# A change to a kernel

A Trainium2 kernel in raw Bass. Each change is traced through the code before it is run; then its result is given, and at the end why.

## The inputs

From the reference program:

~~~python
kernel_name = 'mk_recurrent_d2_jaxref_r4_d6d27f'
~~~

The reference program's inputs, by name, type and shape:

~~~text
L0_attn_x: float32 [4, 1024, 256]
L0_attn_proj_mat: float32 [16, 128]
L0_attn_wq: float32 [256, 256]
L0_attn_bq: float32 [256]
L0_attn_wk: float32 [256, 256]
L0_attn_bk: float32 [256]
L0_attn_wv: float32 [256, 256]
L0_attn_bv: float32 [256]
L0_attn_wo: float32 [256, 256]
L0_attn_bo: float32 [256]
L0_attn_ln1_g: float32 [256]
L0_attn_ln1_b: float32 [256]
L0_attn_w1: float32 [256, 1024]
L0_attn_b1: float32 [1024]
L0_attn_w2: float32 [1024, 256]
L0_attn_b2: float32 [256]
L0_attn_ln2_g: float32 [256]
L0_attn_ln2_b: float32 [256]
L0_ffn_W_r: float32 [256, 256]
L0_ffn_W_k: float32 [256, 256]
L0_ffn_W_v: float32 [256, 256]
L0_ffn_mu_r: float32 [256]
L0_ffn_mu_k: float32 [256]
L1_attn_W_in: float32 [1024, 256]
L1_attn_conv_w: float32 [512, 4]
L1_attn_conv_b: float32 [512]
L1_attn_W_xproj: float32 [48, 512]
L1_attn_W_dt: float32 [512, 16]
L1_attn_b_dt: float32 [512]
L1_attn_A_log: float32 [512, 16]
L1_attn_D_skip: float32 [512]
L1_attn_W_out: float32 [256, 512]
L1_ffn_gate_W: float32 [256, 8]
L1_ffn_gate_b: float32 [8]
L1_ffn_W1: float32 [8, 256, 512]
L1_ffn_b1: float32 [8, 512]
L1_ffn_W2: float32 [8, 512, 256]
L1_ffn_b2: float32 [8, 256]
L1_ffn_ln_gamma: float32 [256]
L1_ffn_ln_beta: float32 [256]
~~~

## The kernel

This version passes the check below. Parts that the changes do not touch are left out, as marked.

~~~python
import numpy as np
from contextlib import ExitStack
import concourse.bass as bass
from concourse import mybir
F32 = mybir.dt.float32
BF16 = mybir.dt.bfloat16
I32 = mybir.dt.int32
ALU = mybir.AluOpType
ACT = mybir.ActivationFunctionType
AX = mybir.AxisListType
B, L, D = 4, 1024, 256
P = 128
TB = L // P
NT = B * TB
KD = D // P
CH = 512
NC_ = L // CH
EPS = 1e-5
H, DH, M = 16, 16, 128
FF = 1024
MF = FF // P
ROUND = 1.5 * 2.0 ** 23
TURN = float(np.nextafter(np.float32(2 * np.pi), np.float32(0)))
RSQRT_SEED = float(0x5F3759DF)
E, HE = 8, 512
# ... lines 26 to 31 stand in the diff
    for s, job in enumerate(FEATURES):
        jobs.append(job)
        if s in AMID:
            jobs.append(AMID[s])
    jobs += [("wo", i) for i in range(2)] + [("vv", i) for i in range(2)] + [("xf", c) for c in range(NC_)]
    return jobs + [j for c in range(NC_) for j in [("h", c, q) for q in range(MF // 2)] + [("w2", c)]]
def sequence():
    seq = [(0, j) for j in PRE]
    for b in range(B):
        seq += [(b, j) for j in body()]
        n = [(b + 1, j) for j in PRE] if b + 1 < B else []
# ... lines 43 to 47 left out
def phase_a(nc, g):
    at, use, taken = {}, {}, [0, 0, 0]
    for i, job in enumerate(SEQ):
        at[job] = i
        taken[i % 3] += 1
        use[job] = taken[i % 3]
    ctx = ExitStack()
    with ctx:
        def sb(name, shape, dt=F32):
            return ctx.enter_context(nc.sbuf_tensor(name, shape, dt))
        def sem(name):
            return ctx.enter_context(nc.semaphore(name))
# ... lines 60 to 64 left out
        prj = sb("prj", [P, M])
        prl = sb("prl", [P, M])
        prs = sb("prs", [P, 3, M], BF16)
        projS = sb("projS", [P, M], BF16)
        cols = sb("cols", [P, 8, KD])
        b1c = sb("b1c", [P, MF])
        omu = sb("omu", [P, 2, KD])
        ident = sb("ident_a", [P, P])
        halfpi = sb("halfpi", [P, 1])
        rnd = sb("rnd", [P, 1])
        bias = sb("bias", [P, 3, D])
        gateb = sb("gateb", [E, 1])
        xin = sb("xin", [P, TB, D])
        xres = sb("xres", [P, TB, D])
        xn = sb("xn_a", [P, TB, D])
        xh = sb("xh", [P, TB, D])
        s1 = sb("s1", [P, TB, D])
        st = sb("st_a", [P, TB, 6])
        mv = sb("mv_a", [P, TB, 2])
        rs = sb("rs_a", [P, 4, TB])
        spare = sb("spare_a", [P, 1])
        xnT = sb("xnT_a", [P, KD, 1 + L])
        x2T = sb("x2T", [P, KD, L])
        qkh = sb("qkh", [P, MF, CH])
# ... lines 89 to 96 stand in the diff
        xr = sb("xr", [P, KD, L])
        xk = sb("xk", [P, KD, L])
        kr = sb("kr", [P, KD, L])
        lgT = xr[0:E, 0, :]
        W = [ctx.enter_context(nc.psum_tensor(f"work{i}", [P, 2 * CH], F32)) for i in range(3)]
        kvp = ctx.enter_context(nc.psum_tensor("kvp", [P, CH], F32))
        atp = ctx.enter_context(nc.psum_tensor("atp", [P, CH], F32))
        sums = (kvp, atp)
        w_in = sem("w_in"); id_in = sem("ident_in"); c_in = sem("cols_in"); a_in = sem("attention_w_in"); p_in = sem("p_in")
        vb_ok = sem("v_bias_ok"); xb_ok = sem("x_bias_ok"); sb_ok = sem("s_bias_ok")
        r_ok = sem("r_ok"); vv_ok = sem("vv_ok"); gl_ok = sem("gl_ok")
        proj_in = sem("proj_in"); proj_split = sem("proj_split"); prep = sem("prep")
        xin_in = sem("xin_in"); xres_in = sem("xres_in"); stored = sem("stored")
        full = [sem(f"full{i}") for i in range(3)]
        dve = sem("dve_chain")
        xn_ok = sem("xn_ok"); x2_ok = sem("x2_ok"); xh_ok = sem("xh_ok"); s1_ok = sem("s1_ok")
# ... lines 113 to 122 stand in the diff
        for c in range(NC_):
            READ["xf", c] = (tr_ok, 6, c + 5)
            READ["w2", c] = (s1_ok, 4, c + 3)
            READ["xn", c] = (xnT_ok, 2, c + 1)
            for q in range(MF // 2):
                READ["h", c, q] = (h_ok, MF, c * MF // 2 + q + 1)
        for i in range(4):
            READ["t", i] = (tr_ok, 6, i + 1)
        for q, job in enumerate(SPLIT):
            READ[job] = (r1_ok, 4, q + 1)
# ... lines 133 to 139 left out
        for n in range(16):
            READ["kf", n] = (rr_ok, 32, n + 1)
            READ["qf", n] = (rr_ok, 32, n + 17)
        READ["gate",] = (lg_ok, 1, 1)
        READ["gl",] = (gl_ok, 1, 1)
        def slot(b, *job):
            return W[at[b, job] % 3]
        def wait_full(e, b, *job):
            e.wait_ge(full[at[b, job] % 3], use[b, job])
        def wait_slot(e, b, *job):
            if at[b, job] >= 3:
                before, name = SEQ[at[b, job] - 3]
                s, per, k = READ[name]
                e.wait_ge(s, before * per + k)
        with nc.Block() as block:
            @block.sync
            def _(sp):
                def load(dst, src, s=w_in):
                    sp.dma_start(dst, src).then_inc(s, 16)
# ... lines 159 to 162 left out
                with nc.allow_non_contiguous_dma(reason="vectors by channel, once"):
                    for i, n in enumerate(("bq", "bk", "ln1_g", "ln1_b", "ln2_g", "ln2_b", "mu_r", "mu_k")):
                        load(cols[:, i, :], g[n].rearrange("(k p) -> p k", p=P), c_in)
                for t, n in ((wk, "wk"), (wv, "wv"), (wq, "wq")):
                    load(t[:, :, :], matrix(n), a_in)
                for r in range(P // DH):
                    load(prj[DH * r:DH * r + DH, :], g["proj"], p_in)
# ... lines 170 to 172 left out
                for i, n in enumerate(("bv", "bo", "b2")):
                    load(bias[:, i, :], g[n].rearrange("(a n) -> a n", a=1).to_broadcast([P, D]))
                for t, n in ((wo, "wo"), (wr, "W_rT"), (wkk, "W_kT"), (wvv, "W_vT"), (w1, "w1"), (w2, "w2"), (gate_w, "gate_W")):
                    load(t[:, :, :], matrix(n))
                sp.wait_ge(proj_split, 7)
                for i, (p, n) in enumerate(STACK):
                    sp.dma_start(projS[p:p + n, :], prs[p:p + n, i, :]).then_inc(proj_in, 16)
                def parts_out(b, q):
                    sp.wait_ge(lo_ok, b * 4 + q + 1)
                    for hd in range(8):
                        sp.dma_start(g["st_s"][q, hd].rearrange("s c t -> c s t"), parts[DH * hd:DH * hd + DH, q % 2, :, :]).then_inc(part_out[q % 2], 16)
                def unit_in(b, u):
                    if u == 0:
                        sp.wait_ge(part_out[0], (b * 2 + 1) * 128)
                    elif u >= 2:
                        sp.wait_ge(rr_ok, b * 32 + 4 * (u - 2) + 4)
# ... lines 189 to 191 left out
                def batch(b, last):
# ... lines 193 to 195 left out
                    if not last:
                        sp.wait_ge(tr_ok, b * 6 + 4)
# ... lines 198 to 224 left out
            def _(pool):
                nc.gpsimd.memset(halfpi[:, :], float(np.float32(np.pi / 2))).then_inc(prep, 1)
                nc.gpsimd.memset(rnd[:, :], ROUND).then_inc(prep, 1)
                nc.gpsimd.memset(kv[:, :, :, :, :], 0.0).then_inc(prep, 1)
                nc.gpsimd.memset(xnT[:, :, 0:1], 0.0).then_inc(prep, 1)
                def low(b, q):
                    pool.wait_ge(mid_ok, b * 4 + q + 1)
                    nc.gpsimd.tensor_tensor(parts[:, q % 2, 2, :], fc[:, q % 3, :], parts[:, q % 2, 1, :], ALU.subtract).then_inc(lo_ok, 1)
                def add_bias(t, i, n, ok):
                    nc.gpsimd.tensor_tensor(t, t, bias[:, i:i + 1, :].to_broadcast([P, n, D]), ALU.add).then_inc(ok, 1)
                def value_bias(b, i):
                    pool.wait_ge(v_ok, b * 2 + i + 1)
                    add_bias(v[:, 4 * i:4 * i + 4, :], 0, 4, vb_ok)
                def before_features(b):
                    low(b, 0)
                    low(b, 1)
                    value_bias(b, 0)
                    low(b, 2)
                    low(b, 3)
# ... lines 244 to 251 stand in the diff
                    for m in range(KD):
                        nc.gpsimd.tensor_tensor(xk[:, m, :], kr[:, m, :], kr[:, m, :], ALU.mult).then_inc(kact_ok, 1)
                    pool.wait_ge(xh_ok, b * 2 * TB + TB)
                    add_bias(s1[:, :, :], 2, TB, sb_ok)
# ... lines 256 to 262 stand in the diff
                        ready(t)
                    v_.bn_stats(st[:, t, :], src[:, t, :]).then_inc(dve, 1)
                link(TB)
                v_.memset(spare[:, :], 0.0).then_inc(dve, 1)
                for t in range(TB):
                    v_.bn_aggr(mv[:, t, :], st[:, t, :]).then_inc(dve, 1)
                link(TB + 1)
                var, y, y2, h = (rs[:, i, :] for i in range(4))
                v_.tensor_scalar(var, mv[:, :, 1], EPS, None, ALU.add).then_inc(dve, 1)
                link(1)
                v_.tensor_scalar(h.bitcast(I32), var.bitcast(I32), 1, None, ALU.logical_shift_right).then_inc(dve, 1)
                link(1)
                v_.tensor_scalar(y.bitcast(I32), h.bitcast(I32), -1.0, RSQRT_SEED, ALU.mult, ALU.add).then_inc(dve, 1)
                link(1)
                for _ in range(3):
                    v_.tensor_tensor(y2, y, y, ALU.mult).then_inc(dve, 1)
                    link(1)
                    v_.scalar_tensor_tensor(y2, y2, -0.5, var, ALU.mult, ALU.mult).then_inc(dve, 1)
                    link(1)
                    v_.scalar_tensor_tensor(y, y2, 1.5, y, ALU.add, ALU.mult).then_inc(dve, 1)
                    link(1)
            def normalise(v_, dst, src, ok):
                for t in range(TB):
                    v_.tensor_scalar(dst[:, t, :], src[:, t, :], mv[:, t, 0:1], rs[:, 1, t:t + 1],
                                     ALU.subtract, ALU.mult).then_inc(ok, 1)
            @block.vector
            def _(dv):
                v_ = nc.vector
                def prepare():
                    dv.wait_ge(c_in, 16 * 8)
                    v_.tensor_scalar(omu[:, :, :], cols[:, 6:8, :], -1.0, 1.0, ALU.mult, ALU.add).then_inc(proj_split, 1)
                    dv.wait_ge(p_in, 16 * 8)
                    v_.tensor_scalar(prj[:, :], prj[:, :], float(np.float32(1 / (8 * np.pi))), None, ALU.mult).then_inc(proj_split, 1)
                    dv.wait_ge(proj_split, 2)
                    src = prj
                    for i in range(3):
                        v_.tensor_copy(prs[:, i, :], src[:, :]).then_inc(proj_split, 1)
                        if i < 2:
                            dv.wait_ge(proj_split, 2 * i + 3)
                            v_.tensor_tensor(prl[:, :], src[:, :], prs[:, i, :], ALU.subtract).then_inc(proj_split, 1)
                            dv.wait_ge(proj_split, 2 * i + 4)
                            src = prl
                    dv.wait_ge(prep, 4)
                def evac_attention(b, q):
                    dv.wait_ge(feat_used, b * 32 + 16 + (6, 8, 14, 16)[q])
                    v_.tensor_copy(aT[:, q // 2, (q % 2) * CH:(q % 2 + 1) * CH], sums[1 - q % 2][:, :]).then_inc(at_ok, 1)
                four = lambda ap, i: ap[:, 4 * i:4 * i + 4, :].rearrange("p t d -> p (t d)")
                def input_norms(b, link):
                    dv.wait_ge(xin_in, b * 16 + 16)
                    layer_norm_stats(v_, link, xin)
# ... lines 313 to 330 stand in the diff
                    dv.wait_ge(hi_ok, b * 4 + q + 1)
                    if q == 3:
                        dv.wait_ge(lo_ok, b * 4 + 1)
                    v_.scalar_tensor_tensor(fc[:, q % 3, :], slot(b, name, m)[:, :], cols[:, "qk".index(name), m:m + 1], parts[:, q % 2, 0, :],
                                            ALU.add, ALU.subtract).then_inc(r1_ok, 1)
                def batch(b, last):
                    n = [2 * LN_LINKS]
# ... lines 338 to 364 stand in the diff
                            if s == 15:
                                dv.wait_ge(stored, b * 48 + 48)
                            if kind == "r":
# ... lines 368 to 375 stand in the diff
                            i = t // 4
                            wait_full(dv, b, "wo", i)
                            v_.tensor_tensor(four(s1, i), slot(b, "wo", i)[:, :], four(xn, i), ALU.add).then_inc(s1_ok, 1)
                            dv.wait_ge(s1_ok, b * 4 + i + 1)
                    dv.wait_ge(xb_ok, b + 1)
                    layer_norm_stats(v_, link, s1, attended)
                    dv.wait_ge(th_ok, b * 2 + 2)
                    normalise(v_, xh, s1, xh_ok)
                    for i in range(2):
                        dv.wait_ge(vv_ok, b * 2 + i + 1)
                        v_.scalar_tensor_tensor(four(v, i), four(v, i), 1.0, xr[:, i, :], ALU.add, ALU.mult).then_inc(out_ok, 1)
                    if not last:
                        dv.wait_ge(xh_ok, b * 2 * TB + TB)
                        input_norms(b + 1, link)
                        dv.wait_ge(x2_ok, b * TB + 2 * TB)
                    dv.wait_ge(sb_ok, b + 1)
                    for c in range(NC_):
                        wait_full(dv, b, "w2", c)
                        v_.tensor_tensor(four(s1, c), slot(b, "w2", c)[:, :], four(s1, c), ALU.add).then_inc(s1_ok, 1)
                    dv.wait_ge(s1_ok, b * 4 + 4)
                    for i in range(2):
                        dv.wait_ge(g_ok, b * 2 + i + 1)
                        v_.tensor_tensor(four(s1, i), four(s1, i), four(v, i), ALU.mult).then_inc(dve, 1)
                    link(2)
                    dv.wait_ge(xres_in, b * 16 + 16)
                    v_.tensor_tensor(s1[:, :, :], s1[:, :, :], xres[:, :, :], ALU.add).then_inc(x1_ok, 1)
# ... lines 402 to 405 left out
                    layer_norm_stats(v_, link, s1)
# ... lines 407 to 411 left out
                    v_.tensor_copy(g["lg"][:, bass.ds(b * TB, TB), :],
                                   slot(b, "gate")[:, 0:TB * E].rearrange("p (t e) -> p t e", t=TB)).then_inc(lg_ok, 1)
                    assert n[0] == (DVE_LINKS if last else DVE_LINKS + 2 * LN_LINKS)
# ... lines 415 to 426 left out
            def _(ac):
                A = nc.scalar.activation
                four = lambda ap, i: ap[:, 4 * i:4 * i + 4, :].rearrange("p t d -> p (t d)")
                def copy_transposed(b, name, c, dst, ok, **scale):
                    wait_full(ac, b, name, c)
                    for k in range(KD):
                        i = A(dst(k), slot(b, name, c)[:, k * CH:(k + 1) * CH], ACT.Identity, **{n: f(k) for n, f in scale.items()})
# ... lines 434 to 436 left out
                def before_features(b):
                    for i in range(4):
                        c = i % 2
                        if (i < 2) == (b > 0):
                            copy_transposed(b, "t", i, lambda k: x2T[:, k, c * CH:(c + 1) * CH], tr_ok,
                                            scale=lambda k: cols[:, 2, k:k + 1], bias=lambda k: cols[:, 3, k:k + 1])
                        else:
                            copy_transposed(b, "t", i, lambda k: xnT[:, k, 1 + c * CH:1 + (c + 1) * CH], tr_ok)
                    def high(q):
# ... lines 446 to 449 left out
                        A(parts[:, q % 2, 0, :], slot(b, name, m)[:, :], ACT.Identity, bias=cols[:, "qk".index(name), m:m + 1]).then_inc(hi_ok, 1)
                    def middle(q):
                        ac.wait_ge(r1_ok, b * 4 + q + 1)
                        A(parts[:, q % 2, 1, :], fc[:, q % 3, :], ACT.Identity).then_inc(mid_ok, 1)
                    def values(i):
# ... lines 455 to 457 left out
                        A(v[:, 4 * i:4 * i + 4, :].rearrange("p t d -> p (t d)"), slot(b, "v", i)[:, :], ACT.Identity).then_inc(v_ok, 1)
# ... lines 459 to 469 left out
                        logits(b - 1)
                    middle(3)
                    values(1)
                def normed(b):
                    for c in range(NC_):
                        copy_transposed(b, "xn", c, lambda k: kr[:, k, c * CH:(c + 1) * CH], xnT_ok)
                def logits(b):
                    wait_full(ac, b, "gl")
                    A(lgT[:, :], slot(b, "gl")[0:E, :], ACT.Identity, bias=gateb[:, 0:1]).then_inc(gl_ok, 1)
                def batch(b, last):
# ... lines 480 to 495 stand in the diff
                    for i in range(2):
                        wait_full(ac, b, "vv", i)
                        A(xr[:, i, :], slot(b, "vv", i)[:, :], ACT.Identity).then_inc(vv_ok, 1)
                    for c in range(NC_):
                        copy_transposed(b, "xf", c, lambda k: x2T[:, k, c * CH:(c + 1) * CH], tr_ok,
                                        scale=lambda k: cols[:, 4, k:k + 1], bias=lambda k: cols[:, 5, k:k + 1])
                    for c in range(NC_):
                        for q in range(MF // 2):
                            wait_full(ac, b, "h", c, q)
                            if c and not q:
                                wait_full(ac, b, "w2", c - 1)
                            for j in range(2):
                                i = A(qkh[:, 2 * q + j, :], slot(b, "h", c, q)[:, j * CH:(j + 1) * CH], ACT.Relu,
                                      bias=b1c[:, 2 * q + j:2 * q + j + 1])
                            i.then_inc(h_ok, 1)
                        if c == 0:
                            for i in range(2):
                                ac.wait_ge(out_ok, b * 2 + i + 1)
                                A(v[:, 4 * i:4 * i + 4, :], v[:, 4 * i:4 * i + 4, :], ACT.Silu, scale=0.5).then_inc(g_ok, 1)
# ... lines 515 to 523 left out
            def _(pe):
                mm = nc.tensor.matmul
                pe.wait_ge(id_in, 16)
                def done(ins, b, *job):
                    ins.then_inc(full[at[b, job] % 3], 1)
                def transposes(b, name, c, src):
                    i = c % 2
                    wait_slot(pe, b, name, c)
                    for k in range(KD):
                        for t in range(4):
                            ins = nc.tensor.transpose(slot(b, name, c)[:, k * CH + t * P:k * CH + (t + 1) * P],
                                                      src[:, 4 * i + t, k * P:(k + 1) * P], ident[:, :])
                    done(ins, b, name, c)
                def by_channel(b, job, w, x, pieces=range(NC_)):
                    m = job[1]
                    if 0 in pieces:
                        wait_slot(pe, b, *job)
                    for c in pieces:
                        for k in range(KD):
                            i = mm(slot(b, *job)[:, c * CH:(c + 1) * CH], w[:, k, m * P:(m + 1) * P], x[:, k, c * CH:(c + 1) * CH],
                                   start=(k == 0), stop=(k == KD - 1))
                    if NC_ - 1 in pieces:
                        done(i, b, *job)
                def by_token(b, job, x, w, nk=KD, pieces=range(4)):
                    if 0 in pieces:
                        wait_slot(pe, b, *job)
                    for t in pieces:
                        for k in range(nk):
                            i = mm(slot(b, *job)[:, t * D:(t + 1) * D], x(k, t), w[:, k, :], start=(k == 0), stop=(k == nk - 1))
                    if 3 in pieces:
                        done(i, b, *job)
                def tokens_of(x, i):
                    return lambda k, t: x[:, k, (4 * i + t) * P:(4 * i + t + 1) * P]
                def before_features(b):
# ... lines 558 to 566 left out
                    pe.wait_ge(tr_ok, b * 6 + (2 if b else 4))
# ... lines 568 to 583 left out
                def logits(b):
                    wait_slot(pe, b, "gl")
                    pe.wait_ge(xnT_ok, b * 2 + 2)
                    for c in range(NC_):
                        for k in range(KD):
                            i = mm(slot(b, "gl")[0:E, c * CH:(c + 1) * CH], gate_w[:, k, :], kr[:, k, c * CH:(c + 1) * CH],
                                   start=(k == 0), stop=(k == KD - 1))
                    done(i, b, "gl")
                def logits_turned(b):
                    wait_slot(pe, b, "gate")
                    pe.wait_ge(gl_ok, b + 1)
                    for t in range(TB):
                        i = nc.tensor.transpose(slot(b, "gate")[:, t * E:(t + 1) * E], lgT[:, t * P:(t + 1) * P], ident[0:E, 0:E])
                    done(i, b, "gate")
                def batch(b, last):
                    def key_turns(s):
                        u, tp = s // 4, s % 4
                        wait_slot(pe, b, "kf", s)
# ... lines 602 to 605 left out
                        for tt in range(2):
                            for hd in range(4):
                                i, e = divmod(hd, 2)
                                t = 2 * tp + tt
                                at = i * CH + tt * 2 * M + e * M
                                ins = mm(slot(b, "kf", s)[:, at:at + M], stack[:, u % 2, hd, t * P:(t + 1) * P], projS[:, :], start=True, stop=True)
                        done(ins, b, "kf", s)
                    def query_turns(s):
                        u, c, e = 4 + s // 4, s // 2 % 2, s % 2
                        wait_slot(pe, b, "qf", s)
                        if s % 4 == 0:
                            pe.wait_ge(st_in[u % 2], (b * 4 + u // 2 + 1) * 48)
                        for i in range(2):
                            ins = mm(slot(b, "qf", s)[:, i * CH:(i + 1) * CH], projS[:, :], stack[:, u % 2, 2 * i + e, c * CH:(c + 1) * CH],
                                     start=True, stop=True)
                        done(ins, b, "qf", s)
                    def key_sums(s):
                        mt, j, tp = s // 8, s // 4 % 2, s % 4
                        pe.wait_ge(feat_ok, b * 64 + 2 * s + 2)
                        if s in (0, 2):
                            pe.wait_ge(vb_ok, b * 2 + 1 + s // 2)
                        g_ = s // 4
                        if tp == 0 and g_ >= 2:
                            pe.wait_ge(kv_ok, b * 8 + 2 * g_ - 2)
                        for tt in range(2):
                            for i in range(2):
                                for cs, f in enumerate((fs, fc)):
# ... lines 633 to 639 stand in the diff
                        pe.wait_ge(kvs_ok, b * 4 + g_ + 1)
                        for e in range(2):
                            ins = nc.tensor.transpose(sums[g_ % 2][:, (2 + e) * M:(3 + e) * M], kvs[:, e * M:(e + 1) * M], ident[:, :])
                        ins.then_inc(kv_turned, 1)
                    def attend(s):
                        mt, j, c, e = s // 8, s // 4 % 2, s // 2 % 2, s % 2
                        pe.wait_ge(feat_ok, b * 64 + 32 + 2 * s + 2)
                        if s == 0:
                            pe.wait_ge(kv_ok, b * 8 + 8)
                        if s in (8, 10):
                            pe.wait_ge(at_ok, b * 4 + (s - 6) // 2)
# ... lines 651 to 657 stand in the diff
                        kind, i = AMID[s]
                        if kind == "r":
                            if not second:
                                if b == 0:
                                    pe.wait_ge(w_in, 16 * 12)
                                pe.wait_ge(mix_ok, b * 4 + 2)
                            by_token(b, ("r", i), tokens_of(xr, i), wr, pieces=(2, 3) if second else (0, 1))
# ... lines 665 to 682 stand in the diff
                    for i in range(2):
                        by_token(b, ("wo", i), tokens_of(aT, i), wo)
                    pe.wait_ge(kact_ok, b * KD + KD)
                    for i in range(2):
                        by_token(b, ("vv", i), tokens_of(xk, i), wvv)
                    for c in range(NC_):
                        pe.wait_ge(xh_ok, b * 2 * TB + 4 * c + 4)
                        transposes(b, "xf", c, xh)
                    for c in range(NC_):
                        pe.wait_ge(tr_ok, b * 6 + 5 + c)
                        for q in range(MF // 2):
                            wait_slot(pe, b, "h", c, q)
                            for j in range(2):
                                m = 2 * q + j
                                for k in range(KD):
                                    ins = mm(slot(b, "h", c, q)[:, j * CH:(j + 1) * CH], w1[:, k, m * P:(m + 1) * P],
                                             x2T[:, k, c * CH:(c + 1) * CH], start=(k == 0), stop=(k == KD - 1))
                            done(ins, b, "h", c, q)
                        pe.wait_ge(h_ok, b * MF + (c + 1) * MF // 2)
# ... lines 702 to 711 left out
DI, NS, DC, DR = 512, 16, 4, 16
KI = DI // P
STEPS = KI * NS
NBB, NCB, NH, NU = 3, 4, 3, KI + 1
# ... lines 716 to 743 left out
TILES0 = tuple(("conv", m) for m in range(KI)) + tuple(("z", m) for m in range(KI))
# ... lines 745 to 757 left out
def half_jobs():
# ... lines 759 to 761 left out
    for b in range(B):
        for i in range(STEPS):
            job = filler(b, *divmod(i, NS))
            if job and job[4] == PIECES[job[1]] - 1:
                at[job[:4]] = len(at)
# ... lines 767 to 770 left out
GROUP = 3
NR, NF, LAG = 6, 9, 6
ND = E * D // P
def phase_me(nc, g):
    AT = half_jobs()
    with ExitStack() as ctx:
        def sb(name, shape, dt=F32):
            return ctx.enter_context(nc.sbuf_tensor(name, shape, dt))
        def sem(name):
            return ctx.enter_context(nc.semaphore(name))
# ... lines 781 to 858 left out
        X = [Q[2][:, i, :] for i in range(2)]
        R0, R1 = Q[3][:, 0, :], Q[3][:, 1, :]
        w_ok = sem("m_w_in"); prep = sem("m_prep"); diag_ok = sem("m_diag"); a_ok = sem("m_a_ok"); x_in = sem("m_x_in")
        bc_st = sem("m_bc_stored"); stored = sem("m_stored")
        b_in = [sem(f"m_b_in{i}") for i in range(NBB)]
        c_in = [sem(f"m_c_in{i}") for i in range(NCB)]
        x_full = sem("m_x_full"); x_read = sem("m_x_read")
        sig_ok = sem("m_sig_ok"); silu_ok = sem("m_silu_ok"); soft_ok = sem("m_soft_ok"); dt_ok = sem("m_dt_ok"); du_ok = sem("m_du_ok")
        dA_ok = sem("m_dA_ok"); dB_ok = sem("m_dB_ok")
        h_ok = sem("m_h_ok"); pr_ok = sem("m_pr_ok"); y_full = sem("m_y_full"); yg_ok = sem("m_yg_ok")
        cst = sem("e_const"); rt = sem("e_route"); rt_pe = sem("e_route_pe"); rt_act = sem("e_route_act"); rt_ok = sem("e_route_ok")
        pads = sem("e_pads"); sc = sem("e_scattered"); ext_in = sem("e_ext_in"); bs = sem("e_bias_split"); b3_in = sem("e_bias_in")
        e_in = sem("e_small_in"); w1_in = sem("e_w1_in"); w2_in = sem("e_w2_in"); b2_in = sem("e_b2_in")
        r_in = [sem(f"e_row_in{i}") for i in range(NR)]; mx_in = [sem(f"e_mx_in{i}") for i in range(4)]
        t1 = sem("e_t1"); t1c = sem("e_t1c"); m1 = sem("e_m1"); m1c = sem("e_m1c")
        t2 = sem("e_t2"); t2c = sem("e_t2c"); m2 = sem("e_m2"); m2c = sem("e_m2c")
        row_ok = sem("e_row_ok"); r1_out = [sem(f"e_r1_out{i}") for i in range(3)]
        ln = sem("e_ln"); fn = sem("e_fn"); sl = sem("e_silu"); fin = sem("e_fin"); og_out = [sem(f"e_og_out{i}") for i in range(NF)]; f_out = sem("e_out")
# ... lines 877 to 882 left out
        with nc.Block() as block:
            @block.sync
            def _(sp):
                def load(dst, src):
                    sp.dma_start(dst, src).then_inc(w_ok, 16)
# ... lines 888 to 966 left out
            def _(pool):
# ... lines 968 to 985 left out
                def silu(b, kind, m):
                    q = tile_at(b, kind, m)
                    dst = (u if kind == "conv" else zs)[:, (b * KI + m) % NU, :]
                    pool.wait_ge(sig_ok, 3 * q + 3)
                    nc.gpsimd.tensor_tensor(dst, dst, sig[:, q % 2, :], ALU.mult).then_inc(silu_ok, 1)
                def rate(t):
                    pool.wait_ge(soft_ok, 2 * t + 2)
                    nc.gpsimd.tensor_tensor(dt[:, t % 2, :], dt[:, t % 2, :], soft[:, :], ALU.add).then_inc(dt_ok, 1)
                def times_c(b, i):
# ... lines 995 to 998 left out
                    pool.wait_ge(h_ok, n + 1)
                    nc.gpsimd.tensor_tensor(pr[:, n % NH, :], h[:, n % NH, :], cb[:, n % NCB, :], ALU.mult).then_inc(pr_ok, 1)
# ... lines 1001 to 1052 left out
                def index(r, n, i):
                    return bass.IndirectOffsetOnAxis(ap=ext[:, r, n, i:i + 1], axis=0)
                for n in range(NTILE):
# ... lines 1056 to 1058 left out
                    nc.gpsimd.indirect_dma_start(rr[:, n % NR, 0:D], None, g["xn1_s"].rearrange("b n d -> (b n) d"), index(0, n, 0)).then_inc(r_in[n % NR], 16)
# ... lines 1060 to 1063 left out
                def second_rows(n):
# ... lines 1065 to 1067 left out
                    nc.gpsimd.indirect_dma_start(rr[:, n % NR, :], None, g["r1_s"], index(1, n, 0)).then_inc(r_in[n % NR], 16)
                def last_rows(n):
                    if n >= 4:
                        pool.wait_ge(fin, 2 * (n - 4) + 2)
                    nc.gpsimd.indirect_dma_start(mx[:, n % 4, :], None, g["mx_s"], index(1, n, 1)).then_inc(mx_in[n % 4], 16)
                def finished(n):
                    pool.wait_ge(fin, 2 * n + 2)
                    nc.gpsimd.indirect_dma_start(g["og_s"], index(1, n, 2), f[:, n % NF, :], None).then_inc(og_out[n % NF], 16)
# ... lines 1076 to 1083 left out
            def _(ac):
                A = nc.scalar.activation
# ... lines 1086 to 1088 left out
                A(acol[:, :, :], acol[:, :, :], ACT.Exp).then_inc(a_ok, 1)
                ac.wait_ge(a_ok, 2)
                def evacuate(b, kind, m, c):
# ... lines 1092 to 1095 left out
                    if kind == "x":
                        if m >= 2 or b:
                            ac.wait_ge(x_full, AT[b - (m < 2), "conv", (m - 2) % KI, 1] + 1)
                        A(xi[:, m % 2, DC - 1 + c * CH:DC - 1 + (c + 1) * CH], src[:, :], ACT.Identity).then_inc(x_read, 1)
                    elif kind == "conv":
# ... lines 1101 to 1103 left out
                        A(half(u[:, t % NU, :], c), src[:, :], ACT.Identity, bias=vecs[:, 0, m:m + 1]).then_inc(x_read, 1)
                    elif kind == "z":
                        if t >= NU:
                            ac.wait_ge(yg_ok, t - NU + 1)
                        A(half(zs[:, t % NU, :], c), src[:, :], ACT.Identity).then_inc(x_read, 1)
                    elif kind == "bc":
# ... lines 1110 to 1112 left out
                        A(half(bc[:, :], c), src[0:2 * NS, :], ACT.Identity).then_inc(x_read, 1)
                    elif kind == "dt":
# ... lines 1115 to 1120 left out
                        A(half(soft[:, :], c), src[:, :], ACT.Abs).then_inc(x_read, 1)
                    else:
                        if b:
                            ac.wait_ge(stored, 16 * b)
                        A(so[:, 2 * c:2 * c + 2, :].rearrange("p t d -> p (t d)"), src[:, :], ACT.Identity).then_inc(x_read, 1)
                def sigmoid(b, kind, m, link):
# ... lines 1127 to 1129 left out
                    if link == 0:
# ... lines 1131 to 1133 left out
                        A(v, (u if kind == "conv" else zs)[:, t % NU, :], ACT.Exp, scale=-1.0).then_inc(sig_ok, 1)
# ... lines 1135 to 1302 left out
                def hidden_turned(r, n):
# ... lines 1304 to 1308 left out
                    for k in range(HE // P):
                        ins = A(hT[:, q % 2, k * P:(k + 1) * P], pT2[:, q % 2, k * P:(k + 1) * P], ACT.Relu,
                                bias=b1c[:, bass.ds(e * (HE // P) + k, 1)])
# ... lines 1312 to 1330 left out
            def _(dv):
# ... lines 1332 to 1344 left out
                def step(ins):
# ... lines 1346 to 1453 left out
                def link(ins):
                    ins.then_inc(ln, 1)
                    c[0] += 1
                    dv.wait_ge(ln, c[0])
                def fuse(n):
# ... lines 1459 to 1462 left out
                    dst = f[:, n % NF, :]
# ... lines 1464 to 1467 left out
                def normalise(q):
# ... lines 1469 to 1476 left out
                    for i in range(GROUP):
                        dst = f[:, (q * GROUP + i) % NF, :]
# ... lines 1479 to 1481 left out
                    for i in range(GROUP):
                        dst = f[:, (q * GROUP + i) % NF, :]
                        v_.scalar_tensor_tensor(dst, dst, y[:, i:i + 1], gamma[:, 1, :], ALU.mult, ALU.add).then_inc(fn, 1)
                def finish(n):
                    dv.wait_ge(sl, n + 1)
                    dv.wait_ge(mx_in[n % 4], 16 * (n // 4) + 16)
                    dst = f[:, n % NF, :]
# ... lines 1489 to 1502 left out
            def _(pe):
                mm = nc.tensor.matmul
# ... lines 1505 to 1508 left out
                def half_job(b, kind, m, c, piece=0):
                    at = AT[b, kind, m, c]
                    dst = X[at % 2]
                    if piece == 0 and at >= 2:
                        pe.wait_ge(x_read, at - 1)
                    if kind in ("x", "z"):
                        pe.wait_ge(x_in, b * 16 + 16)
                        for k in range(KD):
                            ins = mm(dst[:, :], w_in[:, k, (m + KI * (kind == "z")) * P:(m + KI * (kind == "z") + 1) * P],
                                     half(xT[:, k, :], c), start=(k == 0), stop=(k == KD - 1))
                    elif kind == "conv":
                        pe.wait_ge(x_read, AT[b, "x", m, c] + 1)
                        for k in range(2 * piece, 2 * piece + 2):
                            ins = mm(dst[:, :], tapd[:, m, k, :], xi[:, m % 2, c * CH + k:c * CH + k + CH],
                                     start=(k == 0), stop=(k == DC - 1), skip_group_check=True)
                    elif kind == "bc":
                        pe.wait_ge(silu_ok, tile_at(b, "conv", 3) + 1)
                        for k in range(2 * piece, 2 * piece + 2):
                            ins = mm(dst[0:2 * NS + DR, :], w_bc[:, k, :], half(u[:, (b * KI + k) % NU, :], c),
                                     start=(k == 0), stop=(k == KI - 1), skip_group_check=True)
                    elif kind == "dt":
                        pe.wait_ge(x_read, AT[b, "bc", 0, c] + 1)
                        ins = mm(dst[:, :], w_dt[:, m * P:(m + 1) * P], half(dr[0:DR + 1, :], c), start=True, stop=True)
                    else:
                        pe.wait_ge(yg_ok, b * KI + KI)
                        for k in range(KI):
                            ins = mm(dst[:, piece * D:(piece + 1) * D], yT[:, k, (2 * c + piece) * P:(2 * c + piece + 1) * P], w_out[:, k, :],
# ... lines 1536 to 1547 left out
                def add_state(n):
                    pe.wait_ge(pr_ok, n + 1)
                    for c in range(NC_):
                        ins = mm(half(Y, c), ident[:, :], half(pr[:, n % NH, :], c),
# ... lines 1552 to 1566 left out
                for b in range(B):
                    for i in range(STEPS):
                        n = b * STEPS + i
                        m, s = divmod(i, NS)
                        job = filler(b, m, s)
# ... lines 1572 to 1584 left out
                def turned_in(r, n):
# ... lines 1586 to 1589 left out
                    for k in range(KD):
                        ins = nc.tensor.transpose(pT1[:, q % 2, k * P:(k + 1) * P], rr[:, n % NR, k * P:(k + 1) * P], ident[:, :])
                    ins.then_inc(t1, 1)
                def hidden(r, n):
# ... lines 1594 to 1600 left out
                    for k in range(KD):
                        ins = mm(pM1[:, q % 2, :], xsT[:, q % 2, k * P:(k + 1) * P], e_w1[:, k, bass.ds(e * HE, HE)], start=(k == 0), stop=(k == KD - 1))
                    ins.then_inc(m1, 1)
                def hidden_turned(r, n):
# ... lines 1605 to 1608 left out
                    for k in range(HE // P):
                        ins = nc.tensor.transpose(pT2[:, q % 2, k * P:(k + 1) * P], hs[:, q % 2, k * P:(k + 1) * P], ident[:, :])
                    ins.then_inc(t2, 1)
                def rows_out(r, n):
# ... lines 1613 to 1619 left out
                    for k in range(HE // P):
                        ins = mm(pM2[:, q % 2, 0:D], hT[:, q % 2, k * P:(k + 1) * P], e_w2[:, k, bass.ds(e * D, D)],
                                 start=(k == 0), stop=(k == HE // P - 1 and r == 0))
                    if r:
                        ins = mm(pM2[:, q % 2, 0:D], ones3[:, :], bias3[:, bass.ds(e * D, D)], start=False, stop=True)
# ... lines 1625 to 1669 left out
~~~

## The check

Each version is built for the chip and then run in the instruction-level simulator with its race detector on. The run must end, and the outputs must be finite and agree with the reference within bounds. A version can fail by a data race, a semaphore race, a deadlock, NaN or inf, wrong values, a read of memory that it has not written, or a refusal by the build. The simulator fills memory that was never written with NaN and refuses most reads of bytes that still belong to an earlier tile. The race detector takes semaphore waits and drains, with what follows from them, as order. Queue order serves between TensorE's matmuls and transposes, except in the row-tile case below; on another engine it does not order a compute instruction's write after an earlier compute instruction's read, whatever the distance. It also counts as data races, when nothing orders them, two engines on one PSUM bank and 32-partition quadrant, reads included; two matmuls from different row tiles of one tiling mode into one bank and quadrant; and two Pool instructions in which different Q7 cores both read or both write the same 16 partitions, the cores being counted from each operand's start partition. A wait on an engine's compute instruction covers its earlier compute instructions. Most reads of SBUF or PSUM bytes last written under another tensor's name are refused, padding included.

## Change 1, to the kernel above

~~~diff
--- before.py
+++ after.py
@@ -26,6 +26,12 @@
 FEATURES = [("kf", n) for n in range(16)] + [("qf", n) for n in range(16)]
 AMID = {13: ("r", 0), 17: ("r", 1), 20: ("kk", 0), 26: ("kk", 1)}
 TAKEN = {15: ("r", 0), 19: ("r", 1), 22: ("kk", 0), 28: ("kk", 1)}
+NF_ = 4
+AHEAD = 2
+KLAG = 3
+ACT_ROUNDS = tuple(s for s in range(32) if s not in (3, 5, 8, 10, 12, 14, 17, 20, 22, 25, 27, 29, 31))
+BY_ACT = [sum(s in ACT_ROUNDS for s in range(n)) for n in range(33)]
+BY_DVE = [n - BY_ACT[n] for n in range(33)]
 PRE = [("t", i) for i in range(4)] + [("k", 0), ("k", 1), ("v", 0), ("q", 0), ("q", 1), ("v", 1)]
 def body():
     jobs = []
@@ -89,8 +95,8 @@
         parts = qkh[:, 0:6, :].rearrange("p a t -> p (a t)").bitcast(BF16).rearrange("p (r s t) -> p r s t", r=2, s=3)
         stack = sb("stack", [P, 2, 4, L], BF16)
         v = sb("v", [P, TB, D])
-        fs = sb("fs", [P, 4, 2 * CH])
-        fc = sb("fc", [P, 4, 2 * CH])
+        fs = sb("fs", [P, NF_, 2 * CH])
+        fc = sb("fc", [P, NF_, 2 * CH])
         kvs = sb("kvs", [P, 2 * M])
         kv = sb("kv", [P, H // 2, 2, 2, 2 * DH])
         aT = sb("aT", [P, KD, L])
@@ -113,10 +119,10 @@
         tr_ok = sem("tr_ok"); hi_ok = sem("hi_ok"); r1_ok = sem("r1_ok"); mid_ok = sem("mid_ok"); lo_ok = sem("lo_ok")
         part_out = [sem(f"part_out{i}") for i in range(2)]; st_in = [sem(f"stack_in{i}") for i in range(2)]
         v_ok = sem("v_ok")
-        turns_ok = sem("turns_ok"); rr_ok = sem("rr_ok"); ra_ok = sem("ra_ok")
+        turns_a = sem("turns_by_act"); turns_v = sem("turns_by_dve"); rr_ok = sem("rr_ok"); ra_ok = sem("ra_ok")
         feat_ok = sem("feat_ok"); feat_used = sem("feat_used")
         kv_ok = sem("kv_ok"); kvs_ok = sem("kvs_ok"); kv_turned = sem("kv_turned"); at_ok = sem("at_ok")
-        h_ok = sem("h_ok"); mix_ok = sem("mix_ok"); th_ok = sem("th_ok")
+        h_ok = sem("h_ok"); mix_ok = sem("mix_ok"); part_ok = sem("mix_parts"); th_ok = sem("th_ok")
         kr_ok = sem("kr_ok"); kact_ok = sem("kact_ok"); out_ok = sem("out_ok"); g_ok = sem("g_ok")
         x1_ok = sem("x1_ok"); xnT_ok = sem("xnT_ok"); lg_ok = sem("lg_ok")
         READ = {}
@@ -244,8 +250,23 @@
                     value_bias(b, 1)
                 pool.wait_ge(w_in, 16 * 12)
                 before_features(0)
+                def mixture(b, i):
+                    dst = (xr, xk)[i]
+                    for k in range(KD):
+                        nc.gpsimd.tensor_scalar(dst[:, k, :], xnT[:, k, 0:L], omu[:, i, k:k + 1], None, ALU.mult).then_inc(part_ok, 1)
+                        nc.gpsimd.tensor_scalar(aT[:, k, :], xnT[:, k, 1:L + 1], cols[:, 6 + i, k:k + 1], None, ALU.mult).then_inc(part_ok, 1)
+                    for k in range(KD):
+                        pool.wait_ge(part_ok, (b * 2 + i) * 2 * KD + 2 * k + 2)
+                        nc.gpsimd.tensor_tensor(dst[:, k, :], dst[:, k, :], aT[:, k, :], ALU.add).then_inc(mix_ok, 1)
+                    pool.wait_ge(mix_ok, (b * 2 + i) * KD + KD)
                 for b in range(B):
                     pool.wait_ge(tr_ok, b * 6 + 4)
+                    if b:
+                        pool.wait_ge(lg_ok, b)
+                    else:
+                        pool.wait_ge(proj_split, 1)
+                    mixture(b, 0)
+                    mixture(b, 1)
                     pool.wait_ge(x2_ok, b * TB + TB)
                     add_bias(xn[:, :, :], 1, TB, xb_ok)
                     pool.wait_ge(kr_ok, b * KD + KD)
@@ -256,7 +277,7 @@
                     if b + 1 < B:
                         before_features(b + 1)
             LN_LINKS = 2 * TB + 1 + 3 + 9
-            DVE_LINKS = 4 * LN_LINKS + 2 * KD + 2
+            DVE_LINKS = 4 * LN_LINKS + 2
             def layer_norm_stats(v_, link, src, ready=None):
                 for t in range(TB):
                     if ready:
@@ -313,18 +334,6 @@
                     normalise(v_, xn, xin, xn_ok)
                     layer_norm_stats(v_, link, xn, lambda t: dv.wait_ge(xn_ok, b * TB + t + 1))
                     normalise(v_, xin, xn, x2_ok)
-                def mix(b, link, step):
-                    i, k = divmod(step % (2 * KD), KD)
-                    dst = (xr, xk)[i]
-                    if step < 2 * KD:
-                        if step == 0:
-                            dv.wait_ge(tr_ok, b * 6 + 4)
-                        v_.tensor_scalar(dst[:, k, :], xnT[:, k, 0:L], omu[:, i, k:k + 1], None, ALU.mult).then_inc(dve, 1)
-                    else:
-                        if step == 2 * KD:
-                            link(2 * KD)
-                        v_.scalar_tensor_tensor(dst[:, k, :], xnT[:, k, 1:L + 1], cols[:, 6 + i, k:k + 1], dst[:, k, :],
-                                                ALU.mult, ALU.add).then_inc(mix_ok, 1)
                 def remainder(b, q):
                     name, m = SPLIT[q]
                     wait_full(dv, b, name, m)
@@ -338,27 +347,14 @@
                     def link(k):
                         n[0] += k
                         dv.wait_ge(dve, b * DVE_LINKS + n[0])
+                    def whole_turns(s):
+                        job = ("kf", s) if s < 16 else ("qf", s - 16)
+                        wait_full(dv, b, *job)
+                        if s >= NF_:
+                            dv.wait_ge(feat_used, b * 32 + s - NF_ + 1)
+                        v_.tensor_scalar(fs[:, s % NF_, :], slot(b, *job)[:, :], ROUND, None, ALU.add).then_inc(turns_v, 1)
                     for s in range(32):
                         job = ("kf", s) if s < 16 else ("qf", s - 16)
-                        if s % 4 == 2 and 6 <= s <= 18:
-                            g_ = (s - 6) // 4
-                            bank = sums[g_ % 2]
-                            dv.wait_ge(feat_used, b * 32 + 4 * g_ + 4)
-                            v_.tensor_copy(kvs[:, :], bank[:, 0:2 * M]).then_inc(kvs_ok, 1)
-                            dv.wait_ge(kv_turned, b * 4 + g_ + 1)
-                            for e in range(2):
-                                turned = bank[:, (2 + e) * M:(3 + e) * M].rearrange("p (i c d) -> p i c d", i=2, c=2)
-                                v_.tensor_scalar(kv[:, 2 * g_:2 * g_ + 2, e, :, DH * e:DH * e + DH], turned[:, :, :, DH * e:DH * e + DH],
-                                                 1.0 / M, None, ALU.mult).then_inc(kv_ok, 1)
-                        dv.wait_ge(turns_ok, b * 32 + s + 1)
-                        if s == 0:
-                            dv.wait_ge(lo_ok, b * 4 + 4)
-                        v_.scalar_tensor_tensor(fs[:, s % 3, :], fs[:, s % 3, :], ROUND, slot(b, *job)[:, :],
-                                                ALU.subtract, ALU.subtract).then_inc(rr_ok, 1)
-                        dv.wait_ge(rr_ok, b * 32 + s + 1)
-                        v_.tensor_scalar(fc[:, s % 3, :].bitcast(I32), fs[:, s % 3, :].bitcast(I32), 0x7FFFFFFF, None, ALU.bitwise_and).then_inc(ra_ok, 1)
-                        if 4 <= s < 4 + 4 * KD:
-                            mix(b, link, s - 4)
                         if s in TAKEN:
                             kind, i = TAKEN[s]
                             wait_full(dv, b, kind, i)
@@ -368,8 +364,33 @@
                                 v_.tensor_copy(four(xh, i), slot(b, kind, i)[:, :]).then_inc(r_ok, 1)
                             else:
                                 v_.tensor_scalar(kr[:, i, :], slot(b, kind, i)[:, :], 0.0, None, ALU.max).then_inc(kr_ok, 1)
-                        if s in (23, 25, 31):
-                            evac_attention(b, (23, 25, 31).index(s))
+                        if s + 1 < 32 and s + 1 not in ACT_ROUNDS:
+                            whole_turns(s + 1)
+                        if s in ACT_ROUNDS:
+                            dv.wait_ge(turns_a, b * BY_ACT[32] + BY_ACT[s + 1])
+                        else:
+                            dv.wait_ge(turns_v, b * BY_DVE[32] + BY_DVE[s + 1])
+                        v_.scalar_tensor_tensor(fs[:, s % NF_, :], fs[:, s % NF_, :], ROUND, slot(b, *job)[:, :],
+                                                ALU.subtract, ALU.subtract).then_inc(rr_ok, 1)
+                        dv.wait_ge(rr_ok, b * 32 + s + 1)
+                        if s == 0:
+                            dv.wait_ge(lo_ok, b * 4 + 4)
+                        v_.tensor_scalar(fc[:, s % NF_, :].bitcast(I32), fs[:, s % NF_, :].bitcast(I32), 0x7FFFFFFF, None, ALU.bitwise_and).then_inc(ra_ok, 1)
+                        if s % 4 == 2 and 6 <= s <= 18:
+                            g_ = (s - 6) // 4
+                            dv.wait_ge(feat_used, b * 32 + 4 * g_ + 4)
+                            v_.tensor_copy(kvs[:, :], sums[g_ % 2][:, 0:2 * M]).then_inc(kvs_ok, 1)
+                        if s % 4 == 3 and 7 <= s <= 19:
+                            g_ = (s - 7) // 4
+                            bank = sums[g_ % 2]
+                            dv.wait_ge(kv_turned, b * 4 + g_ + 1)
+                            for e in range(2):
+                                turned = bank[:, (2 + e) * M:(3 + e) * M].rearrange("p (i c d) -> p i c d", i=2, c=2)
+                                v_.tensor_scalar(kv[:, 2 * g_:2 * g_ + 2, e, :, DH * e:DH * e + DH], turned[:, :, :, DH * e:DH * e + DH],
+                                                 1.0 / M, None, ALU.mult).then_inc(kv_ok, 1)
+                        if s in (24, 26):
+                            evac_attention(b, (s - 24) // 2)
+                    evac_attention(b, 2)
                     evac_attention(b, 3)
                     def attended(t):
                         if t % 4 == 0:
@@ -480,16 +501,16 @@
                     def whole_turns(s):
                         job = ("kf", s) if s < 16 else ("qf", s - 16)
                         wait_full(ac, b, *job)
-                        if s >= 3:
-                            ac.wait_ge(feat_used, b * 32 + s - 2)
-                        A(fs[:, s % 3, :], slot(b, *job)[:, :], ACT.Identity, bias=rnd[:, :]).then_inc(turns_ok, 1)
+                        if s >= NF_:
+                            ac.wait_ge(feat_used, b * 32 + s - NF_ + 1)
+                        A(fs[:, s % NF_, :], slot(b, *job)[:, :], ACT.Identity, bias=rnd[:, :]).then_inc(turns_a, 1)
                     whole_turns(0)
                     for s in range(32):
-                        if s < 31:
-                            whole_turns(s + 1)
+                        if s + AHEAD in ACT_ROUNDS:
+                            whole_turns(s + AHEAD)
                         ac.wait_ge(ra_ok, b * 32 + s + 1)
-                        A(fs[:, s % 3, :], fs[:, s % 3, :], ACT.Sin, scale=-TURN).then_inc(feat_ok, 1)
-                        A(fc[:, s % 3, :], fc[:, s % 3, :], ACT.Sin, scale=-TURN, bias=halfpi[:, :]).then_inc(feat_ok, 1)
+                        A(fs[:, s % NF_, :], fs[:, s % NF_, :], ACT.Sin, scale=-TURN).then_inc(feat_ok, 1)
+                        A(fc[:, s % NF_, :], fc[:, s % NF_, :], ACT.Sin, scale=-TURN, bias=halfpi[:, :]).then_inc(feat_ok, 1)
                     for i in range(2):
                         ac.wait_ge(r_ok, b * 2 + i + 1)
                         A(four(v, i), four(xh, i), ACT.Tanh, scale=0.5).then_inc(th_ok, 1)
@@ -633,7 +654,7 @@
                                     pair = mt * 4 + 2 * j + i
                                     r = 32 * (2 * i + cs)
                                     ins = mm(sums[g_ % 2][r:r + 32, 0:2 * M], v[:, 2 * tp + tt, pair * 2 * DH:(pair + 1) * 2 * DH],
-                                             f[:, s % 3, i * CH + tt * 2 * M:i * CH + (tt + 1) * 2 * M],
+                                             f[:, s % NF_, i * CH + tt * 2 * M:i * CH + (tt + 1) * 2 * M],
                                              start=(tp == 0 and tt == 0), stop=(tp == 3 and tt == 1))
                         ins.then_inc(feat_used, 1)
                     def turn_sums(g_):
@@ -651,7 +672,7 @@
                         for cs, f in enumerate((fs, fc)):
                             for i in range(2):
                                 a = 2 * j + i
-                                ins = mm(sums[1 - c][32 * a:32 * a + 32, :], kv[:, mt * 4 + a, e, cs, :], f[:, (s + 16) % 3, i * CH:(i + 1) * CH],
+                                ins = mm(sums[1 - c][32 * a:32 * a + 32, :], kv[:, mt * 4 + a, e, cs, :], f[:, (s + 16) % NF_, i * CH:(i + 1) * CH],
                                          start=(e == 0 and cs == 0), stop=(e == 1 and cs == 1))
                         return ins
                     def besides(s, second):
@@ -665,18 +686,18 @@
                         else:
                             pe.wait_ge(mix_ok, b * 4 + 4)
                             by_channel(b, ("kk", i), wkk, xk, pieces=(int(second),))
-                    for s in range(32 + 2):
+                    for s in range(32 + KLAG):
                         if s < 32:
                             key_turns(s) if s < 16 else query_turns(s - 16)
                         if s in AMID:
                             besides(s, False)
                         elif s - 1 in AMID:
                             besides(s - 1, True)
-                        u = s - 2
+                        if s % 4 == 3 and 7 <= s <= 19:
+                            turn_sums((s - 7) // 4)
+                        u = s - KLAG
                         if 0 <= u < 16:
                             key_sums(u)
-                        if s % 4 == 2 and 6 <= s <= 18:
-                            turn_sums((s - 6) // 4)
                         if u >= 16:
                             attend(u - 16).then_inc(feat_used, 1)
                     pe.wait_ge(at_ok, b * 4 + 4)
~~~

### Trace

1. The hunks in order.
   - Constants: NF_=4, AHEAD=2, KLAG=3, ACT_ROUNDS and the prefix counts BY_ACT and BY_DVE.
   - `fs` and `fc`: their depth is now named NF_, still 4.
   - Semaphores: `turns_ok` is split into `turns_a` and `turns_v`; `part_ok` is added.
   - Pool: `mixture` writes xr, xk and aT from xnT, omu and cols, and increments `part_ok` and `mix_ok`.
   - DVE_LINKS loses 2*KD, and the DVE `mix` is deleted.
   - DVE loop: `whole_turns` for the excluded rounds, TAKEN moved to the front, the ring index becomes % NF_, and the kvs copy, kv scaling and attention evacuation move.
   - ACT loop: look-ahead of two rounds, ring % NF_, `turns_a`.
   - PE: ring % NF_, lag of 3, `turn_sums` moved ahead of `key_sums`.

2. Constants by hand. The excluded rounds are 3, 5, 8, 10, 12, 14, 17, 20, 22, 25, 27, 29, 31, which is 13 rounds, so BY_DVE[32]=13 and BY_ACT[32]=19. ACT_ROUNDS begins 0, 1, 2, 4, 6, 7, 9, 11, 13, 15, 16. Hence BY_ACT[1]=1, BY_ACT[2]=2, BY_ACT[3]=3, BY_ACT[5]=4. The allocated sizes of fs and fc do not change.

3. Pool `mixture`. Its tensor_scalar and tensor_tensor operands are SBUF tensors, which Pool may access. For i=0 the part count reaches 4, and the waits `(b*2+i)*2*KD + 2*k + 2` are 2 and 4; for i=1 they are 6 and 8. mix_ok reaches 2 and then 4 per batch, matching PE's `b * 4 + 2` and `b * 4 + 4`. The closing wait on mix_ok orders the reuse of aT between the two mixtures. For b=0, omu is covered by `proj_split, 1`, and cols follows because that DVE instruction waited on c_in. xnT column 0 was memset by Pool itself; queue order does not order that write before this read, and the order comes from the wait chain through `prep` 4 and tr_ok, which a wait on ACT's work carries. This closes on the printed waits.

4. DVE_LINKS. Four LN_LINKS plus the product's `link(2)` remain, and the deleted mix carried `link(2 * KD)`. The formula `4 * LN_LINKS + 2` agrees with the assert for non-last batches in the same way as before. This closes.

5. ACT loop, first trips. The lines are `whole_turns(0)`, then `for s in range(32):` with `if s + AHEAD in ACT_ROUNDS:` and `whole_turns(s + AHEAD)`.
   - Before the loop: round 0 writes fs slot 0, turns_a=1.
   - s=0: 2 is in ACT_ROUNDS, so round 2 writes fs slot 2, turns_a=2.
   - s=1: 3 belongs to DVE, so nothing is issued.
   - s=2: round 4 writes slot 0 after feat_used reaches 1.
   
   Who writes round 1? 1 is in ACT_ROUNDS, so the DVE line `if s + 1 < 32 and s + 1 not in ACT_ROUNDS` at s=0 skips it. On ACT, s + AHEAD starts at 2, so 1 is never reached. The printed hunk has `whole_turns(0)` directly followed by the loop, with no line between. No engine writes round 1's turns.

6. DVE at s=1, b=0. It waits `turns_a, b * BY_ACT[32] + BY_ACT[s + 1]`, that is 2. Round 2's activation supplies the second increment, so the wait passes and does not block. The next instruction reads `fs[:, s % NF_, :]`, slot 1. Has anything written slot 1 earlier? `remainder` and `low` use only fc slots 0 to 2, and `parts` lives in qkh. The first DVE round is 3, in slot 3; round 5, the first printed writer of slot 1, comes later on the same DVE stream. So slot 1 of fs is unwritten at this read, in the first batch, on every schedule. The simulator fills it with NaN.

7. Could the read be harmless? If it were let through, the instruction computes (fs - ROUND) - psum, so the NaN would stay in fs slot 1, the bitwise_and would copy it to fc slot 1, both Sin activations would take it, and key_sums(1) would put it in the sums. It is not masked.

8. Later waits, with turns_a one behind throughout. s=2 needs 3, met by round 4. s=4 needs 4, met by round 6; kf6's PSUM slot needs rr_ok 4, already there. s=6 needs round 7, s=7 needs round 9, s=9 needs round 11, s=11 needs round 13, and each of those slots belonged to a finished round.
   At s=13 the wait is BY_ACT[14]=9, and the ninth activation issued is round 15 (0, 2, 4, 6, 7, 9, 11, 13, 15). Job order is kf13, r0, kf14, kf15, since AMID puts ("r", 0) after 13. The job three before kf15 is kf13, so PE waits `rr_ok` 14, which round 13's own DVE instruction increments. DVE waits ACT, ACT waits `wait_full` for kf15, and PE waits DVE. The run would hang there if it got that far.

9. Fourth ring slot otherwise. Round s waits feat_used of s - 4 + 1, and that completion on PE covers the reads of both fs and fc for the round being replaced. The DVE writer of fc follows rr_ok, itself after the guarded turns. This closes.

10. sums and the kv chain. At s=6 DVE waits feat_used 4, copies kvs, and PE's `turn_sums(0)` runs at iteration 7, before key_sums(4). DVE scales kv at s=7 after kv_turned 1. For the next bank reuse, key_sums(8) at PE iteration 11 waits kv_ok 2. On the PE side key_turns(7) needs rr_ok 5, so there is no cycle here. evac_attention(0) at s=24 waits feat_used 22, which is round 21, reached at PE iteration 24; query_turns for that iteration needs earlier rr_ok values and the stack load behind `st_in`, which itself waits for rr_ok 20. This closes.

11. Ranking. The read of fs slot 1 at round 1 of batch 0 comes first and is certain. The hang at round 13 comes later, and a NaN in the sums would be the result of the same read. The failure should be reported as a read of memory never written; a report of NaN along the way is the nearest alternative, and the hang would be the report only if neither stops the run.

Verdict before the run: it reads memory that it has not written, or goes out of bounds (chance of passing: 2 in 100).

### Result

The version read memory that it had not written, or went out of bounds.

~~~text
RuntimeError: Attempt to read data for sbuf tensor fs (id: 43) accessed memory that's uninitialized
~~~

## Trying a fix

Steps 5 and 6 hold: tensor `fs` is read in slot 1 because nothing issues `whole_turns(1)`; ACT must issue it before its loop. Step 10 missed a cycle: at s=19 DVE's `whole_turns(20)` awaits feat_used 17, hence attend(0), hence kv_ok 8, which DVE gives later. Scaling must precede it.

~~~diff
--- before.py
+++ after.py
@@ -365,4 +365,12 @@
                             else:
                                 v_.tensor_scalar(kr[:, i, :], slot(b, kind, i)[:, :], 0.0, None, ALU.max).then_inc(kr_ok, 1)
+                        if s % 4 == 3 and 7 <= s <= 19:
+                            g_ = (s - 7) // 4
+                            bank = sums[g_ % 2]
+                            dv.wait_ge(kv_turned, b * 4 + g_ + 1)
+                            for e in range(2):
+                                turned = bank[:, (2 + e) * M:(3 + e) * M].rearrange("p (i c d) -> p i c d", i=2, c=2)
+                                v_.tensor_scalar(kv[:, 2 * g_:2 * g_ + 2, e, :, DH * e:DH * e + DH], turned[:, :, :, DH * e:DH * e + DH],
+                                                 1.0 / M, None, ALU.mult).then_inc(kv_ok, 1)
                         if s + 1 < 32 and s + 1 not in ACT_ROUNDS:
                             whole_turns(s + 1)
@@ -381,12 +389,4 @@
                             dv.wait_ge(feat_used, b * 32 + 4 * g_ + 4)
                             v_.tensor_copy(kvs[:, :], sums[g_ % 2][:, 0:2 * M]).then_inc(kvs_ok, 1)
-                        if s % 4 == 3 and 7 <= s <= 19:
-                            g_ = (s - 7) // 4
-                            bank = sums[g_ % 2]
-                            dv.wait_ge(kv_turned, b * 4 + g_ + 1)
-                            for e in range(2):
-                                turned = bank[:, (2 + e) * M:(3 + e) * M].rearrange("p (i c d) -> p i c d", i=2, c=2)
-                                v_.tensor_scalar(kv[:, 2 * g_:2 * g_ + 2, e, :, DH * e:DH * e + DH], turned[:, :, :, DH * e:DH * e + DH],
-                                                 1.0 / M, None, ALU.mult).then_inc(kv_ok, 1)
                         if s in (24, 26):
                             evac_attention(b, (s - 24) // 2)
@@ -506,4 +506,5 @@
                         A(fs[:, s % NF_, :], slot(b, *job)[:, :], ACT.Identity, bias=rnd[:, :]).then_inc(turns_a, 1)
                     whole_turns(0)
+                    whole_turns(1)
                     for s in range(32):
                         if s + AHEAD in ACT_ROUNDS:
~~~

ACT now fills slot 1, so all 19 ACT turns match the BY_ACT counts, and round 13's ninth increment is its own. The moved scaling needs turn_sums(3) at PE iteration 19; that needs rr_ok 18 and kvs_ok 4, both given by DVE's round 18 or earlier. Then attend(0) can run before whole_turns(20). The same order holds at rounds 7, 11 and 15. The remaining risk is a race in the new Pool mixture or in a left-out line. Chance of passing: 85 in 100.

The patched version passed the check.

The run confirms that both mends together pass; neither was run alone, and the patched version was not run on a chip. It cures the missing producer and breaks the printed wait cycle, keeping the 19 and 13 split of rounds. Vector now waits for `kv_turned` before its round's `scalar_tensor_tensor`, giving up that overlap at rounds 7, 11, 15 and 19, though the cycle is at 19 alone.

## Why change 1 failed

The check's rule decides the first fault: a Vector instruction may not read SBUF memory never written. Before the change ACT looked one round ahead, so `whole_turns(0)` and then `whole_turns(s + 1)` reached every round.

The second fault falls under the rule on deadlocks: an engine must not wait on work that itself waits on a later instruction of that engine. Before the change ACT issued every round's turns, and Vector could reach the kv scaling without waiting for the next round's slot.

By the code a chip is harmed too (not run): key block 1's features would come from leftover bytes, and the shifted `turns_a` count would then stop the engines.

The trace in hindsight. The forecast before the first run was right. Steps 5 and 6 decided it, and the result settles which failure comes first.

Step 10 is false in closing the kv chain with "This closes": it checked the reuse of the bank but not the wait for `feat_used` in the Vector rounds. That cycle was never run by itself.

Step 8's hang at round 13 recounts correctly (not run). The patched version lacks it: its ninth `turns_a` increment is round 13 itself. Step 4 rests partly on left-out lines.

To carry over. When a software pipeline's look-ahead grows from one round to `AHEAD`, check that the prologue issues that many rounds, and that each counted wait is met by its own round's producer and not by a later round's increment. When a look-ahead moves to another engine, check that nothing its waits depend on comes later on that engine.
